# A change to a kernel

A Trainium2 kernel in raw Bass. Each change is traced through the code before it is run; then its result is given, and at the end why.

## The inputs

From the reference program:

~~~python
kernel_name = 'mk_adaln_d4_jaxref_r8_7465a9'
~~~

The reference program's inputs, by name, type and shape:

~~~text
L0_attn_hidden_states: float32 [1, 2048, 128]
L0_attn_w_dec_attn: float32 [128, 128]
L0_attn_w_out: float32 [128, 256]
L0_attn_b_out: float32 [128]
L0_ffn_w_r1: float32 [128, 32]
L0_ffn_b_r1: float32 [32]
L0_ffn_w_r2: float32 [32, 8]
L0_ffn_b_r2: float32 [8]
L0_ffn_w_h1: float32 [128, 32]
L0_ffn_b_h1: float32 [32]
L0_ffn_w_h2: float32 [32, 1]
L0_ffn_b_h2: float32 [1]
L0_ffn_expert_w1: float32 [8, 256, 64]
L0_ffn_expert_b1: float32 [8, 64]
L0_ffn_expert_w2: float32 [8, 64, 384]
L0_ffn_expert_b2: float32 [8, 384]
L0_ffn_w_s1: float32 [256, 64]
L0_ffn_b_s1: float32 [64]
L0_ffn_w_s2: float32 [64, 384]
L0_ffn_b_s2: float32 [384]
L0_ffn_shared_weight: float32 []
L0_ffn_w_f1: float32 [128, 256]
L0_ffn_b_f1: float32 [256]
L0_ffn_w_f2: float32 [256, 128]
L0_ffn_b_f2: float32 [128]
L0_ffn_integration_weight: float32 [128]
L0_ffn_mu: float32 [128]
L0_c: float32 [1, 128]
L0_wmod: float32 [128, 768]
L1_attn_w_qkv: float32 [384, 128]
L1_attn_w_out: float32 [128, 128]
L1_attn_b_out: float32 [128]
L1_attn_proj: float32 [8, 16, 128]
L1_ffn_w_in: float32 [512, 128]
L1_ffn_w_out: float32 [128, 256]
L1_ffn_w1: float32 [512, 128]
L1_ffn_w2: float32 [8, 128, 256]
L1_ffn_wg: float32 [2, 128]
L1_ffn_we: float32 [8, 128]
L1_ffn_gb: float32 [2]
L1_ffn_eb: float32 [8]
L1_c: float32 [1, 128]
L1_wmod: float32 [128, 768]
L2_attn_WQ: float32 [16, 8, 128]
L2_attn_WK: float32 [16, 8, 128]
L2_attn_WV: float32 [16, 8, 128]
L2_attn_WO: float32 [128, 128]
L2_attn_gamma: float32 [128]
L2_attn_beta: float32 [128]
L2_ffn_router_weight: float32 [128, 16]
L2_ffn_gate_up_proj: float32 [16, 128, 128]
L2_ffn_gate_up_proj_bias: float32 [16, 128]
L2_ffn_down_proj: float32 [16, 64, 128]
L2_ffn_down_proj_bias: float32 [16, 128]
L2_c: float32 [1, 128]
L2_wmod: float32 [128, 768]
L3_attn_Wz: float32 [128, 128]
L3_attn_bz: float32 [128]
L3_attn_Wx: float32 [128, 128]
L3_attn_bx: float32 [128]
L3_attn_WB: float32 [128, 16]
L3_attn_bB: float32 [16]
L3_attn_WC: float32 [128, 16]
L3_attn_bC: float32 [16]
L3_attn_Wdt: float32 [128, 128]
L3_attn_bdt: float32 [128]
L3_attn_A_log: float32 [128, 16]
L3_attn_Wout: float32 [128, 128]
L3_attn_bout: float32 [128]
L3_ffn_gate_w: float32 [128, 8]
L3_ffn_w1: float32 [8, 128, 512]
L3_ffn_w3: float32 [8, 128, 512]
L3_ffn_w2: float32 [8, 512, 128]
L3_c: float32 [1, 128]
L3_wmod: float32 [128, 768]
~~~

## The kernel

This version passes the check below. Parts that the changes do not touch are left out, as marked.

~~~python
import numpy as np
import concourse.bass as bass
from concourse import mybir
F32 = mybir.dt.float32
BF16 = mybir.dt.bfloat16
U32 = mybir.dt.uint32
ALU = mybir.AluOpType
ACT = mybir.ActivationFunctionType
AX = mybir.AxisListType
S, D, NT, NC, W = 2048, 128, 16, 4, 512
SPEC = [
    ("c0", [("ident", 128), ("mask", 128), ("mask0", 128), ("block", 128), ("iota", 16), ("ind", 16), ("ccol", 4)]),
    ("a0", [("wdec", 128), ("w1o", 128), ("w2o", 128), ("brow0", 128)]),
    ("f0", [("wr1", 32), ("br1", 1), ("wr2", 8), ("br2", 8), ("wh1", 32), ("bh1", 1), ("wh2", 1), ("bh2", 1),
            ("ew1", 1024), ("eb1", 4), ("ew2", 1536), ("eb2a", 384), ("eb2b", 384), ("ws1", 128), ("bs1", 1),
            ("ws2", 384), ("sw", 1), ("wf1", 256), ("bf1", 2), ("wf2", 256), ("bf2", 1), ("iw", 1), ("mu", 1)]),
    ("l1", [("wv1", 128), ("wo1", 128), ("bo1", 128), ("win", 512), ("wou", 256), ("w11", 512), ("w21", 2048),
            ("wge", 10), ("bge", 10)]),
    ("l2", [("wq", 128), ("wqs", 128), ("wk", 128), ("wks", 128), ("wvr", 1024), ("wo2", 128), ("gam", 1), ("bet", 1),
            ("rw", 16), ("gup", 2048), ("gb", 8), ("ub", 8), ("dwn", 1024), ("dbn", 128)]),
    ("l3", [("wz", 128), ("bz", 1), ("wx", 128), ("bx", 1), ("wbc", 32), ("bbc", 32), ("wdt", 128), ("bdt", 1),
            ("alog", 16), ("wo3", 128), ("bo3", 128), ("gw", 8)]),
]
TEMP = [("wmod", 4 * 768), ("wqkv", 24 * 128), ("proj", 8 * 128)]
GROUP_COLS = {g: sum(n for _, n in items) for g, items in SPEC}
NG = {"L0A": 0, "L0F": 1, "L1A": 2, "L1F": 3, "L2A": 4, "L2F": 5, "L3A": 6, "L3F": 7}
class Tok:
    def __init__(self, key, n, t):
        self.key, self.n, self.t = key, n, t
class Buf:
    def __init__(self, ap, w=()):
        self.ap, self.w = ap, list(w)
class Op:
    def __init__(self, alts, deps, queued=None):
        self.alts, self.deps, self.queued = alts, deps, queued
class Queues:
    ENG = ["PE", "ACT", "DVE", "POOL", "SP"]
    LAT = {"PE": 200, "ACT": 180, "DVE": 150, "POOL": 160, "SP": 0}
    def __init__(self):
        self.items = {e: [] for e in self.ENG}
        self.count = {}
        self.known = {e: {} for e in self.ENG}
        self.free = {e: 0.0 for e in self.ENG}
        self.tset = None
        self.warm = 0.0
    def start(self, alt, deps):
        eng, _, _, tset, _ = alt
# ... lines 48 to 51 left out
    def emit(self, alt, deps):
        eng, fn, cost, tset, dma = alt
# ... lines 54 to 56 left out
        if eng == "PE":
# ... lines 58 to 60 left out
            self.warm += cost + slow
            cost += slow
        need = {}
        for d in deps:
            if self.known[eng].get(d.key, 0) < d.n:
                need[d.key] = max(need.get(d.key, 0), d.n)
        self.known[eng].update(need)
        key, by = (dma, 16) if dma else (eng, 1)
        self.count[key] = self.count.get(key, 0) + by
        self.items[eng].append((sorted(need.items()), fn, key, by))
        self.free[eng] = t + (50 if dma else cost)
        return Tok(key, self.count[key], t + cost + (0 if dma else self.LAT[eng]))
class Slots:
    def __init__(self, bufs):
        self.bufs, self.promised, self.n, self.line = list(bufs), 0, len(bufs), []
    def take(self, k):
        self.bufs.sort(key=lambda b: max([x.t for x in b.w], default=0))
        out, self.bufs = self.bufs[:k], self.bufs[k:]
        return out
    def give(self, b, toks):
        b.w = list(toks)
        self.bufs.append(b)
class Strand:
    def __init__(self, pri, gen):
        self.pri, self.gen, self.value, self.done = pri, gen, None, False
        self.step(None)
    def step(self, val):
        try:
            self.req = self.gen.send(val)
        except StopIteration as e:
            self.done, self.value, self.req = True, e.value, None
def run(queues, streams):
    live = [Strand(pri, g) for pri, g in enumerate(streams)]
    while True:
        live = [s for s in live if not s.done]
        if not live:
            return
        best = None
        for s in live:
            req = s.req
            if isinstance(req, Op):
                alt = min(req.alts, key=lambda a: queues.start(a, req.deps) + a[2])
                k = (queues.start(alt, req.deps), s.pri)
                if best is None or k[0] < best[0][0] - 1 or (abs(k[0] - best[0][0]) <= 1 and k[1] < best[0][1]):
                    best = (k, s, alt)
                continue
            got = None
            if req[0] == "take" and len(req[1].bufs) >= req[2]:
                got = req[1].take(req[2])
            elif req[0] == "reserve":
                if s not in req[1].line:
                    req[1].line.append(s)
                if req[1].line[0] is s and req[1].n - req[1].promised >= req[2]:
                    req[1].line.pop(0)
                    req[1].promised += req[2]
                    got = True
            elif req[0] == "until" and req[1]():
                got = True
            elif req[0] == "spawn":
                got = [Strand(s.pri, g) for g in req[1]]
                live += got
            elif req[0] == "join" and all(x.done for x in req[1]):
                got = [x.value for x in req[1]]
            if got is not None:
                best = (None, s, got)
                break
        assert best is not None, ("stuck", [(s.pri, s.req[0], s.req[2:]) for s in live])
        k, s, what = best
        if k is not None and s.req.queued:
            s.req.queued()
        s.step(what if k is None else queues.emit(what, s.req.deps))
def par(gens, wide):
    todo, out = iter(enumerate(gens)), {}
    def worker():
        for i, g in todo:
            out[i] = yield from g
    hands = yield ("spawn", [worker() for _ in range(wide)])
    yield ("join", hands)
    return [out[i] for i in sorted(out)]
SETS = {"Gelu": ("gelu",), "Tanh": ("exp", "gelu"), "Exp": ("exp", "lnexp"), "Ln": ("lnexp",), "Sqrt": ("sqrt",)}
def width(ap):
    n = 1
    for k in ap.shape[1:]:
        n *= k
    return n
def build(nc, x_d, cs_d, w3_d, pk, temps, out_d):
    from contextlib import ExitStack
    ctx = ExitStack()
    with ctx:
        def sb(name, shape, dt=F32):
            return ctx.enter_context(nc.sbuf_tensor(name, shape, dt))
        Q = Queues()
        G = {g: sb("g_" + g, [128, n]) for g, n in GROUP_COLS.items()}
        V = {}
# ... lines 155 to 159 left out
        xs = sb("xs", [128, NT, D])
# ... lines 161 to 166 left out
        NTILE = 34
        tiles = sb("tiles", [128, NTILE * W])
        CQ = sb("CQ", [128, 16, 128])
        GR = sb("GR", [128, 8, 128])
        mc = sb("mc", [128, 24])
        pc = sb("pc", [128, 64])
        Acol = sb("Acol", [128, 16])
        brow2 = sb("brow2", [128, 128])
        identb = sb("identb", [128, 128], BF16)
        oneb = sb("oneb", [128, W], BF16)
        zerob = sb("zerob", [128, W], BF16)
        gwt = sb("gwt", [128, 128])
        carry2 = sb("carry2", [128, NC, 8])
        carry3 = sb("carry3", [128, NC, 16])
        sm = [sb(f"sm{c}", [128, 620]) for c in range(NC)]
        sm0 = [sb(f"sma{i}", [128, 12]) for i in range(NT)]
        smu = [sb(f"smu{c}", [128, 32], U32) for c in range(NC)]
        ohb_sb = sb("ohb", [128, W], BF16)
        psum = [ctx.enter_context(nc.psum_tensor(f"ps{i}", [128, W], F32)) for i in range(8)]
        PS = Slots([Buf(p[:, :]) for p in psum])
        TL = Slots([Buf(tiles[:, i * W:(i + 1) * W]) for i in range(NTILE)])
        SR = Slots([Buf(s) for s in S_buf])
        MK = Slots([Buf(mask_sb[:, :, :])])
        R3 = Slots([])
        VX = Slots([Buf(v[:, :, :, :]) for v in vext])
        def PEop(fn, cost, deps):
            return Op([("PE", fn, cost, None, None)], deps)
        def MM(chains, deps, passes=4, zero=True):
            cost = 0
            for out, prods in chains:
                cost += sum(passes * width(r) / 2.4 + 3 for _, r in prods)
            def fn(e):
                for out, prods in chains:
                    for i, (l, r) in enumerate(prods):
                        last = e.matmul(out, l, r, start=(i == 0), stop=(i == len(prods) - 1))
                return last
            return PEop(fn, cost, deps)
        def MMadd(prods, deps, stop=False, start=False):
            cost = sum(4 * width(r) / 2.4 + 3 for _, _, r in prods)
            def fn(e):
                for i, (o, l, r) in enumerate(prods):
                    last = e.matmul(o, l, r, start=start and i == 0, stop=stop and i == len(prods) - 1)
                return last
            return PEop(fn, cost, deps)
        def MMsum(prods, deps, left):
            at = []
            def queued():
                at.append(left[0])
                left[0] -= 1
            def fn(e):
                for i, (o, l, r) in enumerate(prods):
                    last = e.matmul(o, l, r, start=at[0] == left[1] and i == 0, stop=at[0] == 1 and i == len(prods) - 1)
                return last
            return Op([("PE", fn, sum(4 * width(r) / 2.4 + 3 for _, _, r in prods), None, None)], deps, queued)
        def TR(pairs, deps):
            def fn(e):
                for o, i in pairs:
                    last = e.transpose(o, i, V["ident"])
                return last
            return PEop(fn, len(pairs) * 107, deps)
        def AC(out, in_, func, deps, bias=0.0, scale=1.0, accum=None):
            f = getattr_act(func)
            def fn(e):
                if accum is not None:
                    return e.activation(out, in_, f, bias=bias, scale=scale, accum_out=accum)
                return e.activation(out, in_, f, bias=bias, scale=scale)
            cost = 70 + width(out) / 1.2 + 93 * (sum(not isinstance(x, float) for x in (bias, scale)) + (accum is not None))
            return Op([("ACT", fn, cost, SETS.get(func), None)], deps)
        def vec(fn, out, deps, eng, n=None, rate=1.0):
            n = n or width(out)
            c = {"DVE": 68 + rate * n / 0.96, "POOL": 120 + n * (3.5 if rate < 1 else 2.15)}
            return Op([(g, fn, c[g], None, None) for g in eng], deps)
        def TS(out, a, s1, s2, op0, op1, deps, eng=("DVE",), rate=1.0):
            if op1 is None:
                return vec(lambda e: e.tensor_scalar(out, a, s1, None, op0), out, deps, eng, rate=rate)
            return vec(lambda e: e.tensor_scalar(out, a, s1, s2, op0, op1), out, deps, eng, rate=rate)
        def TT(out, a, b, op, deps, eng=("DVE",)):
            return vec(lambda e: e.tensor_tensor(out, a, b, op), out, deps, eng)
        def STT(out, a, s, b, op0, op1, deps):
            return vec(lambda e: e.scalar_tensor_tensor(out=out, in0=a, scalar=s, in1=b, op0=op0, op1=op1),
                       out, deps, ("DVE",))
        def CP(out, a, deps, eng=("DVE",)):
            return vec(lambda e: e.tensor_copy(out, a), out, deps, eng)
        def EV(out, a, deps):
            return Op([("ACT", lambda e: e.activation(out, a, ACT.Copy), 60 + width(out) / 1.2, None, None),
                       ("DVE", lambda e: e.tensor_copy(out, a), 68 + width(out) / 0.96, None, None)], deps)
        def RED(out, a, op, deps, negate=False):
            return vec(lambda e: e.tensor_reduce(out, a, AX.X, op, negate=negate), a, deps, ("DVE",))
        def many(fns, n, deps, eng=("DVE",)):
            def fn(e):
                for f in fns:
                    last = f(e)
                return last
            return Op([(g, fn, len(fns) * (70 if g == "DVE" else 120) + n * (1.04 if g == "DVE" else 2.0), None, None)
                       for g in eng], deps)
        def DMA(out, in_, key, deps, size):
            return Op([("SP", lambda e: e.dma_start(out, in_), 2000 + size / 180.0, None, key)], deps)
        BOTH = ("DVE", "POOL")
        take = lambda pool, k=1: ("take", pool, k)
        load = {}
        done = {}
        xt = [None] * NC
        hTt, Vt = [None] * NC, [None] * NC
        L0A_last = []
        c2t, c3t = {}, {}
        def tile4(b):
            return b.rearrange("p (t n) -> p t n", t=4)
        def tl(ap, i):
            return ap[:, i * 128:(i + 1) * 128]
        tbase = {}
        at = 0
# ... lines 278 to 280 left out
        NTEMP = -(-at // W)
        wmod = tiles[:, 0:3072].rearrange("p (l n) -> p l n", l=4)
        wqkv = tiles[0:16, 3072:6144].rearrange("p (h n) -> p h n", h=24)
        proj = tiles[0:16, 6144:7168].rearrange("p (h n) -> p h n", h=8)
        def loads():
            tmp = TL.take(NTEMP)
            xv = x_d.rearrange("a (n p) d -> p (a n) d", p=128)
            load["c0"] = yield DMA(G["c0"][:, :], pk["c0"], "d_c0", [], 128 * 4 * GROUP_COLS["c0"])
            xt[0] = [(yield DMA(xs[:, 0:4, :], xv[:, 0:4, :], "d_x0", [], 1 << 18))]
            load["wmod"] = yield DMA(tiles[:, 0:3072], temps["wmod"], "d_wmod", [], 128 * 4 * 3072)
            load["a0"] = yield DMA(G["a0"][:, :], pk["a0"], "d_a0", [], 128 * 4 * GROUP_COLS["a0"])
            for c in range(1, NC):
                xt[c] = [(yield DMA(xs[:, 4 * c:4 * c + 4, :], xv[:, 4 * c:4 * c + 4, :], f"d_x{c}", [], 1 << 18))]
            load["f0"] = yield DMA(G["f0"][:, :], pk["f0"], "d_f0", [], 128 * 4 * GROUP_COLS["f0"])
            a = yield DMA(tiles[0:16, 3072:6144], temps["wqkv"], "d_wqkv", [], 16 * 4 * 3072)
            b = yield DMA(tiles[0:16, 6144:7168], temps["proj"], "d_proj", [], 16 * 4 * 1024)
            load["qkv"] = [a, b]
            for g in ("l1", "l2", "l3"):
                load[g] = yield DMA(G[g][:, :], pk[g], "d_" + g, [], 128 * 4 * GROUP_COLS[g])
            load["tmp"] = tmp
        def prep():
# ... lines 302 to 305 left out
            a = yield vec(lambda e: e.memset(oneb[:, :], 1.0), oneb[:, :], [], ("DVE",))
            done["oneb"] = a
            a = yield vec(lambda e: e.memset(zerob[:, :], 0.0), zerob[:, :], [], ("DVE",))
            done["zerob"] = a
            done["vones"] = []
            for v in vext:
                a = yield vec(lambda e, v=v: e.memset(v[:, :, :, 16:17], 1.0), v[:, :, :, 16], [], ("POOL",))
                done["vones"].append(a)
            a = yield vec(lambda e: e.memset(pc[:, 0:1], -0.5), pc[:, 0:1], [], ("POOL",))
            done["half"] = a
            a = yield AC(pc[:, 4:8], V["ccol"], "Tanh", [lc], scale=0.5)
            a = yield STT(pc[:, 8:12], pc[:, 4:8], 1.0, V["ccol"], ALU.add, ALU.mult, [a])
            a = yield TS(pc[:, 12:16], pc[:, 8:12], 0.5, None, ALU.mult, None, [a])
            sc = pc[:, 12:16]
            (b,) = yield take(PS)
            t = yield MM([(b.ap[:, 6 * l + s:6 * l + s + 1], [(wmod[:, l, 128 * s:128 * s + 128], sc[:, l:l + 1])])
                          for l in range(4) for s in range(6)], [a, lw] + b.w)
            t2 = yield CP(mc[:, :], b.ap[:, 0:24], [t])
            mc3 = mc[:, :].rearrange("p (l s) -> p l s", l=4)
            t3 = yield TS(mc3[:, :, 1:5:3], mc3[:, :, 1:5:3], 1.0, None, ALU.add, None, [t2])
            done["mc"] = t3
# ... lines 327 to 346 left out
            GA = lambda l: GR[:, l, :]
            GB = lambda l: GR[:, 4 + l, :]
# ... lines 349 to 396 left out
            l3 = load["l3"]
            t1 = yield AC(Acol[:, :], V["alog"], "Exp", [l3])
            t2 = yield TS(Acol[:, :], Acol[:, :], -1.0, None, ALU.mult, None, [t1])
            t3 = yield TS(V["wo3"], V["wo3"], 0.5, None, ALU.mult, None, [l3], BOTH)
            t3 = yield TT(V["wo3"], V["wo3"], GA(3), ALU.mult, [t3, ga], BOTH)
            t4 = yield TT(V["bo3"], V["bo3"], GA(3), ALU.mult, [l3, ga], BOTH)
            t5 = yield TS(V["bz"], V["bz"], 0.5, None, ALU.mult, None, [l3], BOTH)
            done["L3A"] = [t2, t3, t4, t5]
            t6 = yield TS(GB(3), GB(3), 0.5, None, ALU.mult, None, [gb], BOTH)
            done["L3F"] = [t6, l3]
        ring = {}
        def stream3():
            yield ("until", lambda: "l3" in load)
            for c in range(NC):
                for e in range(8):
                    (b,) = yield take(R3)
                    t = yield DMA(b.ap, w3_d[e], b.sem, b.w, 128 * 4 * 1536)
                    ring[c, e] = (b, t)
        def norm(c, k, deps):
            l, half = divmod(k, 2)
            st = sm[c][:, 0:24].rearrange("p (t n) -> p t n", t=4)
            mv = sm[c][:, 24:32].rearrange("p (t n) -> p t n", t=4)
            rs = sm[c][:, 32:36]
            a = yield many([lambda e, i=i: e.bn_stats(st[:, i, :], xs[:, 4 * c + i, :]) for i in range(4)], 512, xt[c])
            a = yield many([lambda e, i=i: e.bn_aggr(mv[:, i, :], st[:, i, :]) for i in range(4)], 104, [a])
            b = yield TS(rs, mv[:, :, 1], 1e-5, None, ALU.add, None, [a], ("POOL",))
            b = yield TT(rs, rs, pc[:, 0:1].broadcast_to([128, 4]), ALU.pow, [b, done["half"]], ("POOL",))
            (xn,) = yield take(TL)
            t = yield many([lambda e, i=i: e.tensor_scalar(tl(xn.ap, i), xs[:, 4 * c + i, :], mv[:, i, 0:1], rs[:, i:i + 1],
                                                           ALU.subtract, ALU.mult) for i in range(4)], 512, [b] + xn.w)
            (p,) = yield take(PS)
            t2 = yield TR([(tl(p.ap, i), tl(xn.ap, i)) for i in range(4)], [t, load["c0"]] + p.w)
            TL.give(xn, [t2])
            if deps is None:
                dst, w = hT0[:, c * W:(c + 1) * W], []
                h = Buf(dst)
            else:
                (h,) = yield take(TL)
                dst, w = h.ap, h.w
            o = 6 * l + 3 * half
            t3 = yield AC(dst, p.ap, "Identity", [t2, done["mc"]] + w, bias=mc[:, o:o + 1], scale=mc[:, o + 1:o + 2])
            PS.give(p, [t3])
            return h, t3, t
        def topk(c, E, lg, t):
            s = sm[c]
            mx = s[:, 100:132].rearrange("p (t n) -> p t n", t=4)
            ix = smu[c][:, :].rearrange("p (t n) -> p t n", t=4)
            ixf = s[:, 132:140].rearrange("p (t n) -> p t n", t=4)
            w = s[:, 140:148].rearrange("p (s t) -> p s t", s=2)
            oh = s[:, 160:160 + 8 * E].rearrange("p (t s n) -> p t s n", t=4, s=2)
            a = yield many([lambda e, i=i: e.max(mx[:, i, :], lg[:, i, :]) for i in range(4)], 4 * E, [t])
            b = yield many([lambda e, i=i: e.max_index(ix[:, i, :], mx[:, i, :], lg[:, i, :]) for i in range(4)], 8 * E, [a])
            b = yield CP(ixf, ix[:, :, 0:2], [b])
            io = V["iota"][:, 0:E].unsqueeze(1).broadcast_to([128, 4, E])
            o0 = yield TT(oh[:, :, 0, :], io, ixf[:, :, 0:1].broadcast_to([128, 4, E]), ALU.is_equal, [b])
            o1 = yield TT(oh[:, :, 1, :], io, ixf[:, :, 1:2].broadcast_to([128, 4, E]), ALU.is_equal, [b])
            a = yield TT(w[:, 1, :], mx[:, :, 1], mx[:, :, 0], ALU.subtract, [a])
            a = yield AC(w[:, 1, :], w[:, 1, :], "Exp", [a])
            d = yield TS(w[:, 0, :], w[:, 1, :], 1.0, None, ALU.add, None, [a])
            d = yield vec(lambda e: e.reciprocal(w[:, 0, :], w[:, 0, :]), w[:, 0, :], [d], ("DVE",))
            d = yield TT(w[:, 1, :], w[:, 1, :], w[:, 0, :], ALU.mult, [d])
            return oh, w, [o0, o1, d]
        def weights(c, E, oh, w, ts):
            s = sm[c]
            se = s[:, 300:300 + 4 * E].rearrange("p (t n) -> p t n", t=4)
            s2 = s[:, 364:364 + 4 * E].rearrange("p (t n) -> p t n", t=4)
            a = yield TT(se, oh[:, :, 0, :], w[:, 0, :].unsqueeze(2).broadcast_to([128, 4, E]), ALU.mult, ts)
            b = yield TT(s2, oh[:, :, 1, :], w[:, 1, :].unsqueeze(2).broadcast_to([128, 4, E]), ALU.mult, ts)
            a = yield TT(se, se, s2, ALU.add, [a, b])
            return se, a
        def project_out(c, a, t, w, ws):
            (p,) = yield take(PS)
            t2 = yield MM([(tl(p.ap, i), [(tl(a, i), w)]) for i in range(4)], t + ws + p.w)
            xc = xs[:, 4 * c:4 * c + 4, :]
            t3 = yield TT(xc, tile4(p.ap), xc, ALU.add, [t2] + xt[c])
            PS.give(p, [t3])
            xt[c] = [t3]
            return t2
# ... lines 475 to 482 left out
        def bias_rows(c, row, t):
            xc = xs[:, 4 * c:4 * c + 4, :]
            a = yield TT(xc, xc, row.unsqueeze(1).broadcast_to([128, 4, 128]), ALU.add, t + xt[c], ("POOL",))
            xt[c] = [a]
        def L0A(c):
# ... lines 488 to 507 left out
            def qtile(i):
# ... lines 509 to 545 left out
                for j0 in range(0, nk, 4):
# ... lines 547 to 552 left out
                    pr = [(tl(PT.ap, j - j0), Vp[:, j, :]) for j in js]
                    def fn(e, pr=pr, first=j0 == 0, fin=js[-1] == nk - 1, o=o):
                        for q, (a, b) in enumerate(pr):
                            x = e.matmul(o, a, b, start=first and q == 0, stop=fin and q == len(pr) - 1)
                        return x
# ... lines 558 to 569 left out
            a = yield TT(tile4(Bt.ap), tile4(Bt.ap), GR[:, 0, :].unsqueeze(1).broadcast_to([128, 4, 128]), ALU.mult,
                         [a, done["G0"]], BOTH)
            xc = xs[:, 4 * c:4 * c + 4, :]
            a = yield TT(xc, xc, tile4(Bt.ap), ALU.add, [a] + xt[c], BOTH)
            TL.give(Bt, [a])
            xt[c] = [a]
            TL.promised -= 8
            L0A_last.append(last + outs)
            if len(L0A_last) == NC:
                after = [t for ts in L0A_last for t in ts]
                for i in range(3):
                    R3.give(Buf(early[:, 3 * i * W:3 * (i + 1) * W]), after)
                    R3.bufs[-1].sem = f"r3_{i}"
                for i in range(9, 16):
                    TL.give(Buf(early[:, i * W:(i + 1) * W]), after)
                TL.n += 7
        def L0F(c):
            (mk,) = yield take(MK)
            yield ("reserve", TL, 23)
            yield ("until", lambda: "f0c" in done and "identb" in done and "gcol" in done)
            lf = load["f0"]
            fc = done["f0c"]
            I, tI, _ = yield from norm(c, 1, [])
            s = sm[c]
            (p,) = yield take(PS)
            t = yield MM([(p.ap[0:32, :], [(V["wr1"], I.ap)])], [tI, lf] + p.w)
# ... lines 596 to 614 left out
            tm = {}
            def mask(k, m):
                if True:
                    (p,) = yield take(PS)
# ... lines 619 to 816 left out
                t = yield TT(tile4(B.ap), tile4(p.ap), V["block"].unsqueeze(1).broadcast_to([128, 4, 128]), ALU.mult, [t] + B.w)
# ... lines 818 to 842 left out
        def L1F(c):
# ... lines 844 to 878 left out
            tse = yield TT(pe, pe, den.unsqueeze(2).broadcast_to([128, 4, 8]), ALU.mult, [t, d])
            def swiglu(wt, j):
                ps = yield take(PS, 2)
                t1 = yield MM([(ps[0].ap, [(wt[:, 128 * j:128 * j + 128], h.ap)])], [th, l1] + ps[0].w)
# ... lines 883 to 904 left out
            PS.give(p, [t])
            def routed(i, tx=t):
                xi = xs[:, 4 * c + i, :]
                for half in range(2):
# ... lines 909 to 998 left out
        def L2F(c):
# ... lines 1000 to 1009 left out
            oh, w, ts = yield from topk(c, 16, lg, t)
            se, tse = yield from weights(c, 16, oh, w, ts)
            (p,) = yield take(PS)
            t = yield TR([(tl(p.ap[0:16, :], i), se[:, i, :]) for i in range(4)], [tse] + p.w)
            (sT,) = yield take(TL)
            tsT = yield EV(sT.ap[0:16, :], p.ap[0:16, :], [t] + sT.w)
            PS.give(p, [tsT])
            wt = done["L2F"]
            (Y,) = yield take(PS)
            def fn(e):
                e.matmul(Y.ap, zerob[0:1, 0:128], zerob[0:1, :], start=True, stop=False)
                for i in range(4):
                    x = e.matmul(tl(Y.ap, i), tl(sT.ap[0:16, :], i), V["dbn"][0:16, :], start=False, stop=False)
                return x
            t = yield PEop(fn, 1100, [tsT, done["zerob"]] + wt + Y.w)
            TL.give(sT, [t])
            gu = V["gup"].rearrange("p (e f a) -> p e f a", e=16, a=2)
            dw = V["dwn"].rearrange("p (k n) -> p k n", k=8)
            tY = t
            def expert(m):
                ps = yield take(PS, 3)
                t1 = yield MM([(ps[0].ap, [(gu[:, 2 * m:2 * m + 2, :, 0], h.ap)])], [th, l2] + ps[0].w)
                t2 = yield MM([(ps[1].ap, [(gu[:, 2 * m:2 * m + 2, :, 1], h.ap)])], [th, l2] + ps[1].w)
                (g, T, u, x) = yield take(TL, 4)
                t3 = yield CP(x.ap.rearrange("p (t a n) -> p t a n", t=4, a=2),
                              se[:, :, 2 * m:2 * m + 2].unsqueeze(3).broadcast_to([128, 4, 2, 64]), [tse] + x.w, BOTH)
                t3 = yield TR([(tl(ps[2].ap, i), tl(x.ap, i)) for i in range(4)], [t3] + ps[2].w)
                TL.give(x, [t3])
                a = yield TS(g.ap, ps[0].ap, V["gb"][:, m:m + 1], 7.0, ALU.add, ALU.min, [t1, l2] + g.w)
                PS.give(ps[0], [a])
                b = yield AC(u.ap, ps[1].ap, "Identity", [t2] + wt + u.w, bias=V["ub"][:, m:m + 1])
                PS.give(ps[1], [b])
                b = yield TS(u.ap, u.ap, -6.0, 8.0, ALU.max, ALU.min, [b], BOTH, rate=0.5)
                a2 = yield AC(T.ap, g.ap, "Tanh", [a] + T.w, scale=0.851)
                b = yield TT(u.ap, u.ap, ps[2].ap, ALU.mult, [b, t3])
                PS.give(ps[2], [b])
                a = yield STT(g.ap, T.ap, 1.0, g.ap, ALU.add, ALU.mult, [a2])
                TL.give(T, [a])
                a = yield TT(g.ap, g.ap, u.ap, ALU.mult, [a, b], BOTH)
                TL.give(u, [a])
                t = yield MMsum([(tl(Y.ap, i), tl(g.ap, i), dw[:, m, :]) for i in range(4)], [a, tY] + wt, left)
                TL.give(g, [t])
                return t2, t
# ... lines 1053 to 1061 left out
        def L3A(c):
# ... lines 1063 to 1119 left out
            TL.give(dx, [x[1] for x in rr])
            t = max((x[2] for x in rr), key=lambda x: x.n)
            t = yield STT(tz.ap, tz.ap, 1.0, Y.ap, ALU.add, ALU.mult, [t, tzt])
            PS.give(Y, [t])
            t = yield from project_out(c, tz.ap, [t], V["wo3"], wt)
            TL.give(tz, [t])
            TL.promised -= 12
        def L3F(c):
            yield ("reserve", TL, 13)
            yield ("until", lambda: "L3F" in done)
            wt = done["L3F"]
            h, th, tx = yield from norm(c, 7, [])
            s = sm[c]
            (p,) = yield take(PS)
            t = yield MM([(p.ap[:, 8 * i:8 * i + 8], [(tl(h.ap, i), V["gw"])]) for i in range(4)], [th] + wt + p.w)
            lg = s[:, 52:84].rearrange("p (t n) -> p t n", t=4)
            t = yield CP(lg, p.ap[:, 0:32].rearrange("p (t n) -> p t n", t=4), [t])
            PS.give(p, [t])
            oh, w, ts = yield from topk(c, 8, lg, t)
            se, tse = yield from weights(c, 8, oh, w, ts)
            (acc,) = yield take(TL)
            tacc = [[] for _ in range(4)]
            def expert(e):
                yield ("until", lambda: (c, e) in ring)
                rb, tr = ring[c, e]
                w1, w3 = rb.ap[:, 0:512], rb.ap[:, 512:1024]
                w2 = rb.ap[:, 1024:1536].rearrange("p (f n) -> p f n", f=4)
                hid, tH = [], []
                for f in range(4):
                    ps = yield take(PS, 2)
                    t1 = yield MM([(ps[0].ap, [(tl(w1, f), h.ap)])], [th, tr] + ps[0].w)
                    t2 = yield MM([(ps[1].ap, [(tl(w3, f), h.ap)])], [th, tr] + ps[1].w)
                    (T, u) = yield take(TL, 2)
                    a = yield AC(T.ap, ps[0].ap, "Tanh", [t1] + T.w, scale=0.5)
                    b = yield EV(u.ap, ps[1].ap, [t2] + u.w)
                    PS.give(ps[1], [b])
                    a = yield STT(T.ap, T.ap, 1.0, ps[0].ap, ALU.add, ALU.mult, [a])
                    PS.give(ps[0], [a])
                    a = yield TT(T.ap, T.ap, u.ap, ALU.mult, [a, b], BOTH)
                    TL.give(u, [a])
                    hid.append(T)
                    tH.append(a)
                (p,) = yield take(PS)
                t = yield MM([(tl(p.ap, i), [(tl(hid[f].ap, i), w2[:, f, :]) for f in range(4)]) for i in range(4)], tH + [tr] + p.w)
                R3.give(rb, [t])
                for q in hid:
                    TL.give(q, [t])
                free = []
                yield ("until", lambda: turn[0] == e)
                for i in range(4):
                    ai = tl(acc.ap, i)
                    if e == 0:
                        tacc[i] = yield TS(ai, tl(p.ap, i), se[:, i, e:e + 1], None, ALU.mult, None, [t, tse] + acc.w)
                    else:
                        tacc[i] = yield STT(ai, tl(p.ap, i), se[:, i, e:e + 1], ai, ALU.mult, ALU.add, [t, tse, tacc[i]])
                    free.append(tacc[i])
                turn[0] += 1
                PS.give(p, free)
                return t2
            turn = [0]
            t2 = yield from par([expert(e) for e in range(8)], 2)
            TL.give(h, t2)
            a = yield TT(tile4(acc.ap), tile4(acc.ap), GR[:, 7, :].unsqueeze(1).broadcast_to([128, 4, 128]), ALU.mult, tacc + wt, BOTH)
            xc = xs[:, 4 * c:4 * c + 4, :]
            a = yield TT(xc, xc, tile4(acc.ap), ALU.add, [a] + xt[c], BOTH)
            TL.give(acc, [a])
            ov = out_d.rearrange("a (n p) d -> p (a n) d", p=128)
            yield DMA(ov[:, 4 * c:4 * c + 4, :], xc, "d_out", [a], 1 << 18)
            TL.promised -= 13
        decay = sb("decay_sb", [128, 1])
        def consts():
            load["decay"] = yield DMA(decay[:, :], pk["decay"], "d_decay", [], 512)
        def chunk(c):
            for layer in (L0A, L0F, L1A, L1F, L2A, L2F, L3A, L3F):
                if layer is L2A:
                    yield ("until", lambda: "decay" in load)
                yield from layer(c)
        run(Q, [chunk(c) for c in range(NC)] + [loads(), prep(), stream3(), consts()])
        sems = {k: ctx.enter_context(nc.semaphore("s_" + k)) for k in Q.count}
        block = ctx.enter_context(nc.Block())
        def play(name, eng):
            for waits, fn, key, by in Q.items[name]:
                for k, n in waits:
                    eng.wait_ge(sems[k], n)
                fn(eng).then_inc(sems[key], by)
        @block.sync
        def _(eng):
            play("SP", eng)
            eng.wait_ge(sems["d_out"], Q.count["d_out"])
        @block.tensor
        def _(eng):
            play("PE", eng)
        @block.scalar
        def _(eng):
            play("ACT", eng)
        @block.vector
        def _(eng):
            play("DVE", eng)
        @block.gpsimd
        def _(eng):
            play("POOL", eng)
FUNCS = {"Sqrt": ACT.Sqrt, "Relu": ACT.Relu, "Gelu": ACT.Gelu, "Tanh": ACT.Tanh, "Exp": ACT.Exp, "Ln": ACT.Ln, "Abs": ACT.Abs, "Identity": ACT.Identity}
def getattr_act(name):
    return FUNCS[name]
def _laid_out(d):
    f = np.float32
    col = lambda a: np.asarray(a, f).reshape(-1, 1)
    rows = lambda a: np.broadcast_to(np.asarray(a, f).reshape(1, -1), (128, np.asarray(a).size))
    A = {k: np.asarray(v) for k, v in d.items()}
    p = np.arange(128)
    out = {}
    out["ident"] = np.eye(128, dtype=f)
    out["mask"] = np.where(p[None, :] < p[:, None], 0.0, -1e30).astype(f)
    m0 = out["mask"].copy()
    m0[0, 0] = 0.0
    out["mask0"] = m0
    out["block"] = (p[None, :] // 32 == p[:, None] // 32).astype(f)
    out["iota"] = np.broadcast_to(np.arange(16, dtype=f), (128, 16))
    out["ind"] = (p[:, None] // 8 == np.arange(16)[None, :]).astype(f)
    out["ccol"] = np.concatenate([col(A[f"L{l}_c"]) for l in range(4)], 1)
    out["wdec"] = A["L0_attn_w_dec_attn"]
    out["w1o"] = A["L0_attn_w_out"][:, :128].T
    out["w2o"] = A["L0_attn_w_out"][:, 128:].T
    out["brow0"] = rows(A["L0_attn_b_out"])
    F = lambda n: A["L0_ffn_" + n]
    out["wr1"], out["br1"], out["wr2"], out["br2"] = F("w_r1"), col(F("b_r1")), F("w_r2"), rows(F("b_r2"))
    out["wh1"], out["bh1"], out["wh2"], out["bh2"] = F("w_h1"), col(F("b_h1")), F("w_h2"), np.broadcast_to(col(F("b_h2")), (128, 1))
    w = F("expert_w1").reshape(8, 2, 128, 64)
    out["ew1"] = w.transpose(2, 1, 0, 3).reshape(128, 1024)
# ... lines 1249 to 1264 left out
    F = lambda n: A["L1_ffn_" + n]
# ... lines 1266 to 1270 left out
    F = lambda n: A["L2_attn_" + n]
# ... lines 1272 to 1278 left out
    F = lambda n: A["L2_ffn_" + n]
# ... lines 1280 to 1285 left out
    F = lambda n: A["L3_attn_" + n]
# ... lines 1287 to 1305 left out
    F = lambda n: A["L3_ffn_" + n]
# ... lines 1307 to 1320 left out
def kernel(**inputs):
# ... lines 1322 to 1325 left out
    ap = {k: nc.dram_tensor(k, a.shape, F32, kind="ExternalInput").ap() for k, a in arrays.items()}
    out = nc.dram_tensor("out", (1, S, D), F32, kind="ExternalOutput").ap()
# ... lines 1328 to 1333 left out
~~~

## The check

Each version is built for the chip and then run in the instruction-level simulator with its race detector on. The run must end, and the outputs must be finite and agree with the reference within bounds. A version can fail by a data race, a semaphore race, a deadlock, NaN or inf, wrong values, a read of memory that it has not written, or a refusal by the build. The simulator fills memory that was never written with NaN and refuses most reads of bytes that still belong to an earlier tile.

## Change 1, to the kernel above

~~~diff
--- before.py
+++ after.py
@@ -8,8 +8,9 @@
 ACT = mybir.ActivationFunctionType
 AX = mybir.AxisListType
 S, D, NT, NC, W = 2048, 128, 16, 4, 512
+NJ = (2 * W + 8 * 127) // 128
 SPEC = [
-    ("c0", [("ident", 128), ("mask", 128), ("mask0", 128), ("block", 128), ("iota", 16), ("ind", 16), ("ccol", 4)]),
+    ("c0", [("ident", 128), ("mask", 128), ("mask0", 128), ("block", 128), ("iota", 16), ("ind", 16), ("ccol", 4), ("pio", 1)]),
     ("a0", [("wdec", 128), ("w1o", 128), ("w2o", 128), ("brow0", 128)]),
     ("f0", [("wr1", 32), ("br1", 1), ("wr2", 8), ("br2", 8), ("wh1", 32), ("bh1", 1), ("wh2", 1), ("bh2", 1),
             ("ew1", 1024), ("eb1", 4), ("ew2", 1536), ("eb2a", 384), ("eb2b", 384), ("ws1", 128), ("bs1", 1),
@@ -68,7 +69,7 @@
         key, by = (dma, 16) if dma else (eng, 1)
         self.count[key] = self.count.get(key, 0) + by
         self.items[eng].append((sorted(need.items()), fn, key, by))
-        self.free[eng] = t + (50 if dma else cost)
+        self.free[eng] = t + (cost if not dma else 1050 if eng == "POOL" else 50)
         return Tok(key, self.count[key], t + cost + (0 if dma else self.LAT[eng]))
 class Slots:
     def __init__(self, bufs):
@@ -174,7 +175,7 @@
         brow2 = sb("brow2", [128, 128])
         identb = sb("identb", [128, 128], BF16)
         oneb = sb("oneb", [128, W], BF16)
-        zerob = sb("zerob", [128, W], BF16)
+        zerob = sb("zerob", [128, 128], BF16)
         gwt = sb("gwt", [128, 128])
         carry2 = sb("carry2", [128, NC, 8])
         carry3 = sb("carry3", [128, NC, 16])
@@ -182,6 +183,12 @@
         sm0 = [sb(f"sma{i}", [128, 12]) for i in range(NT)]
         smu = [sb(f"smu{c}", [128, 32], U32) for c in range(NC)]
         ohb_sb = sb("ohb", [128, W], BF16)
+        trib = sb("trib", [128, 128], BF16)
+        edge = sb("edge", [128, 16])
+        smb = [sb(f"smb{c}", [128, 64], BF16) for c in range(NC)]
+        slot = [sb(f"slot{c}", [128, 24], U32) for c in range(NC)]
+        sx = [nc.dram_tensor(f"sx{c}", (NJ * 128, D), F32, kind="Internal").ap() for c in range(NC)]
+        so = [nc.dram_tensor(f"so{c}", (NJ * 128, D), F32, kind="Internal").ap() for c in range(NC)]
         psum = [ctx.enter_context(nc.psum_tensor(f"ps{i}", [128, W], F32)) for i in range(8)]
         PS = Slots([Buf(p[:, :]) for p in psum])
         TL = Slots([Buf(tiles[:, i * W:(i + 1) * W]) for i in range(NTILE)])
@@ -261,6 +268,12 @@
                        for g in eng], deps)
         def DMA(out, in_, key, deps, size):
             return Op([("SP", lambda e: e.dma_start(out, in_), 2000 + size / 180.0, None, key)], deps)
+        def GATHER(out, rows, ix, key, deps, size):
+            return Op([("POOL", lambda e: e.indirect_dma_start(out, None, rows, bass.IndirectOffsetOnAxis(ap=ix, axis=0)),
+                        3000 + size / 250.0, None, key)], deps)
+        def SCATTER(rows, ix, in_, key, deps, size):
+            return Op([("POOL", lambda e: e.indirect_dma_start(rows, bass.IndirectOffsetOnAxis(ap=ix, axis=0), in_, None),
+                        3000 + size / 250.0, None, key)], deps)
         BOTH = ("DVE", "POOL")
         take = lambda pool, k=1: ("take", pool, k)
         load = {}
@@ -313,6 +326,18 @@
                 done["vones"].append(a)
             a = yield vec(lambda e: e.memset(pc[:, 0:1], -0.5), pc[:, 0:1], [], ("POOL",))
             done["half"] = a
+            a = yield TS(trib[:, :], V["mask"], 0.0, None, ALU.is_lt, None, [lc])
+            a = yield TT(trib[:, :], trib[:, :], V["ident"], ALU.subtract, [a])
+            b = yield TS(edge[:, :], V["iota"], 128.0, None, ALU.mult, None, [lc])
+            done["route"] = [a, b]
+            (z,) = yield take(TL)
+            a = yield vec(lambda e: e.memset(z.ap[:, 0:128], 0.0), z.ap[:, 0:128], z.w, ("DVE",))
+            done["blank"] = []
+            for c in range(NC):
+                t = yield DMA(sx[c].rearrange("(p n) d -> p n d", n=NJ), z.ap[:, 0:128].unsqueeze(1).broadcast_to([128, NJ, 128]),
+                              f"d_z{c}", [a], NJ << 16)
+                done["blank"].append(t)
+            TL.give(z, done["blank"])
             a = yield AC(pc[:, 4:8], V["ccol"], "Tanh", [lc], scale=0.5)
             a = yield STT(pc[:, 8:12], pc[:, 4:8], 1.0, V["ccol"], ALU.add, ALU.mult, [a])
             a = yield TS(pc[:, 12:16], pc[:, 8:12], 0.5, None, ALU.mult, None, [a])
@@ -404,15 +429,7 @@
             done["L3A"] = [t2, t3, t4, t5]
             t6 = yield TS(GB(3), GB(3), 0.5, None, ALU.mult, None, [gb], BOTH)
             done["L3F"] = [t6, l3]
-        ring = {}
-        def stream3():
-            yield ("until", lambda: "l3" in load)
-            for c in range(NC):
-                for e in range(8):
-                    (b,) = yield take(R3)
-                    t = yield DMA(b.ap, w3_d[e], b.sem, b.w, 128 * 4 * 1536)
-                    ring[c, e] = (b, t)
-        def norm(c, k, deps):
+        def norm(c, k, deps, keep=False):
             l, half = divmod(k, 2)
             st = sm[c][:, 0:24].rearrange("p (t n) -> p t n", t=4)
             mv = sm[c][:, 24:32].rearrange("p (t n) -> p t n", t=4)
@@ -426,7 +443,8 @@
                                                            ALU.subtract, ALU.mult) for i in range(4)], 512, [b] + xn.w)
             (p,) = yield take(PS)
             t2 = yield TR([(tl(p.ap, i), tl(xn.ap, i)) for i in range(4)], [t, load["c0"]] + p.w)
-            TL.give(xn, [t2])
+            if not keep:
+                TL.give(xn, [t2])
             if deps is None:
                 dst, w = hT0[:, c * W:(c + 1) * W], []
                 h = Buf(dst)
@@ -436,7 +454,7 @@
             o = 6 * l + 3 * half
             t3 = yield AC(dst, p.ap, "Identity", [t2, done["mc"]] + w, bias=mc[:, o:o + 1], scale=mc[:, o + 1:o + 2])
             PS.give(p, [t3])
-            return h, t3, t
+            return (h, t3, t, xn, t2) if keep else (h, t3, t)
         def topk(c, E, lg, t):
             s = sm[c]
             mx = s[:, 100:132].rearrange("p (t n) -> p t n", t=4)
@@ -577,12 +595,12 @@
             L0A_last.append(last + outs)
             if len(L0A_last) == NC:
                 after = [t for ts in L0A_last for t in ts]
-                for i in range(3):
+                for i in range(4):
                     R3.give(Buf(early[:, 3 * i * W:3 * (i + 1) * W]), after)
                     R3.bufs[-1].sem = f"r3_{i}"
-                for i in range(9, 16):
+                for i in range(12, 16):
                     TL.give(Buf(early[:, i * W:(i + 1) * W]), after)
-                TL.n += 7
+                TL.n += 4
         def L0F(c):
             (mk,) = yield take(MK)
             yield ("reserve", TL, 23)
@@ -1017,11 +1035,11 @@
             wt = done["L2F"]
             (Y,) = yield take(PS)
             def fn(e):
-                e.matmul(Y.ap, zerob[0:1, 0:128], zerob[0:1, :], start=True, stop=False)
+                e.matmul(Y.ap, zerob[0:1, :], oneb[0:1, :], start=True, stop=False)
                 for i in range(4):
                     x = e.matmul(tl(Y.ap, i), tl(sT.ap[0:16, :], i), V["dbn"][0:16, :], start=False, stop=False)
                 return x
-            t = yield PEop(fn, 1100, [tsT, done["zerob"]] + wt + Y.w)
+            t = yield PEop(fn, 1100, [tsT, done["zerob"], done["oneb"]] + wt + Y.w)
             TL.give(sT, [t])
             gu = V["gup"].rearrange("p (e f a) -> p e f a", e=16, a=2)
             dw = V["dwn"].rearrange("p (k n) -> p k n", k=8)
@@ -1124,67 +1142,146 @@
             t = yield from project_out(c, tz.ap, [t], V["wo3"], wt)
             TL.give(tz, [t])
             TL.promised -= 12
+        def places(c, oh, ts):
+            s = sm[c]
+            ohf = s[:, 160:224]
+            a = yield CP(smb[c][:, :], ohf, ts)
+            (p,) = yield take(PS)
+            def fn(e):
+                b = smb[c]
+                e.matmul(p.ap[:, 0:64], trib[:, :], b[:, :], start=True, stop=False)
+                for k in range(1, 8):
+                    e.matmul(p.ap[:, 8 * k:64], oneb[:, 0:128], b[:, 0:64 - 8 * k], start=False, stop=k == 7)
+                for k in range(8):
+                    x = e.matmul(p.ap[:, 64:72], oneb[:, 0:128], b[:, 8 * k:8 * k + 8], start=k == 0, stop=k == 7)
+                return x
+            t = yield PEop(fn, 16 * 64, [a, done["oneb"]] + done["route"] + p.w)
+            more = s[:, 300:332].rearrange("p (e n) -> p e n", e=8)
+            rows, end, first = s[:, 332:340], s[:, 340:348], s[:, 348:356]
+            a = yield TT(more, p.ap[:, 64:72].unsqueeze(2).broadcast_to([128, 8, 4]),
+                         edge[:, 0:4].unsqueeze(1).broadcast_to([128, 8, 4]), ALU.is_gt, [t])
+            a = yield RED(rows, more, ALU.add, [a])
+            a = yield TS(rows, rows, 128.0, None, ALU.mult, None, [a])
+            a = yield vec(lambda e: e.tensor_tensor_scan(end, oneb[:, 0:8], rows, 0.0, ALU.mult, ALU.add), end, [a], ("DVE",))
+            b = yield TT(first, end, rows, ALU.subtract, [a])
+            at = s[:, 364:428].rearrange("p (g n) -> p g n", g=8)
+            b = yield TT(at, p.ap[:, 0:64].rearrange("p (g n) -> p g n", g=8), first.unsqueeze(1).broadcast_to([128, 8, 8]),
+                         ALU.add, [b])
+            PS.give(p, [b])
+            b = yield TT(at, at, ohf.rearrange("p (g n) -> p g n", g=8), ALU.mult, [b])
+            b = yield RED(s[:, 356:364], at, ALU.add, [b])
+            b = yield CP(slot[c][:, 0:8], s[:, 356:364], [b])
+            over = s[:, 490:490 + 8 * NJ].rearrange("p (j n) -> p j n", j=NJ)
+            a = yield TT(over, end.unsqueeze(1).broadcast_to([128, NJ, 8]), edge[:, 0:NJ].unsqueeze(2).broadcast_to([128, NJ, 8]),
+                         ALU.is_le, [a])
+            a = yield RED(s[:, 428:428 + NJ], over, ALU.add, [a])
+            a = yield TS(s[:, 428:428 + NJ], s[:, 428:428 + NJ], 7.0, 128.0, ALU.min, ALU.mult, [a])
+            a = yield TS(slot[c][:, 8:8 + NJ], s[:, 428:428 + NJ], V["pio"], None, ALU.add, None, [a])
+            return b, a
         def L3F(c):
             yield ("reserve", TL, 13)
             yield ("until", lambda: "L3F" in done)
             wt = done["L3F"]
-            h, th, tx = yield from norm(c, 7, [])
+            h, th, tx, xn, txn = yield from norm(c, 7, [], keep=True)
             s = sm[c]
             (p,) = yield take(PS)
             t = yield MM([(p.ap[:, 8 * i:8 * i + 8], [(tl(h.ap, i), V["gw"])]) for i in range(4)], [th] + wt + p.w)
+            TL.give(h, [t])
             lg = s[:, 52:84].rearrange("p (t n) -> p t n", t=4)
             t = yield CP(lg, p.ap[:, 0:32].rearrange("p (t n) -> p t n", t=4), [t])
             PS.give(p, [t])
             oh, w, ts = yield from topk(c, 8, lg, t)
-            se, tse = yield from weights(c, 8, oh, w, ts)
-            (acc,) = yield take(TL)
-            tacc = [[] for _ in range(4)]
-            def expert(e):
-                yield ("until", lambda: (c, e) in ring)
-                rb, tr = ring[c, e]
+            tpl, twx = yield from places(c, oh, ts)
+            ring = {}
+            def stream():
+                for j in range(NJ):
+                    (b,) = yield take(R3)
+                    t = yield GATHER(b.ap, w3_d.rearrange("e p n -> (e p) n"), slot[c][:, 8 + j:9 + j], b.sem, [twx] + b.w, 128 * 4 * 1536)
+                    ring[j] = (b, t)
+            land = yield take(TL, 4)
+            XT, tXT, out = {}, {}, {}
+            def rows():
+                for g in range(8):
+                    t = yield SCATTER(sx[c], slot[c][:, g:g + 1], tl(xn.ap, g // 2), f"d_s{c}", [tpl, tx, done["blank"][c]], 1 << 16)
+                TL.give(xn, [t, txn])
+                for q in range(4):
+                    n = min(4, NJ - 4 * q)
+                    ld = land[q].ap[:, 0:128 * n]
+                    t2 = yield DMA(ld.rearrange("p (j d) -> p j d", j=n),
+                                   sx[c][512 * q:512 * q + 128 * n].rearrange("(j p) d -> p j d", p=128), f"d_l{c}{q}", [t] + land[q].w, n << 16)
+                    land[q].t = t2
+                o = 6 * 3 + 3
+                for q in range(4):
+                    n = min(4, NJ - 4 * q)
+                    (p,) = yield take(PS)
+                    t = yield TR([(tl(p.ap, i), tl(land[q].ap, i)) for i in range(n)], [land[q].t] + p.w)
+                    TL.give(land[q], [t])
+                    (x,) = yield take(TL)
+                    t = yield AC(x.ap[:, 0:128 * n], p.ap[:, 0:128 * n], "Identity", [t, done["mc"]] + x.w,
+                                 bias=mc[:, o:o + 1], scale=mc[:, o + 1:o + 2])
+                    PS.give(p, [t])
+                    XT[q], tXT[q] = x, t
+            left = {q: min(4, NJ - 4 * q) for q in range(4)}
+            hold = {q: [] for q in range(4)}
+            tout = {q: [] for q in range(4)}
+            back = []
+            def expert(j):
+                q, i = divmod(j, 4)
+                yield ("until", lambda: j in ring and q in XT)
+                rb, tr = ring[j]
                 w1, w3 = rb.ap[:, 0:512], rb.ap[:, 512:1024]
                 w2 = rb.ap[:, 1024:1536].rearrange("p (f n) -> p f n", f=4)
-                hid, tH = [], []
-                for f in range(4):
-                    ps = yield take(PS, 2)
-                    t1 = yield MM([(ps[0].ap, [(tl(w1, f), h.ap)])], [th, tr] + ps[0].w)
-                    t2 = yield MM([(ps[1].ap, [(tl(w3, f), h.ap)])], [th, tr] + ps[1].w)
-                    (T, u) = yield take(TL, 2)
-                    a = yield AC(T.ap, ps[0].ap, "Tanh", [t1] + T.w, scale=0.5)
-                    b = yield EV(u.ap, ps[1].ap, [t2] + u.w)
-                    PS.give(ps[1], [b])
-                    a = yield STT(T.ap, T.ap, 1.0, ps[0].ap, ALU.add, ALU.mult, [a])
-                    PS.give(ps[0], [a])
-                    a = yield TT(T.ap, T.ap, u.ap, ALU.mult, [a, b], BOTH)
-                    TL.give(u, [a])
-                    hid.append(T)
-                    tH.append(a)
+                x = tl(XT[q].ap, i)
+                ps = yield take(PS, 2)
+                t1 = yield MM([(tl(ps[0].ap, f), [(tl(w1, f), x)]) for f in range(4)], [tXT[q], tr] + ps[0].w)
+                t2 = yield MM([(tl(ps[1].ap, f), [(tl(w3, f), x)]) for f in range(4)], [tXT[q], tr] + ps[1].w)
+                hold[q].append(t2)
+                if len(hold[q]) == left[q]:
+                    TL.give(XT[q], hold[q])
+                (T,) = yield take(TL)
+                a = yield AC(T.ap, ps[0].ap, "Tanh", [t1] + T.w, scale=0.5)
+                a = yield STT(T.ap, T.ap, 1.0, ps[0].ap, ALU.add, ALU.mult, [a])
+                PS.give(ps[0], [a])
+                a = yield TT(T.ap, T.ap, ps[1].ap, ALU.mult, [a, t2])
+                PS.give(ps[1], [a])
                 (p,) = yield take(PS)
-                t = yield MM([(tl(p.ap, i), [(tl(hid[f].ap, i), w2[:, f, :]) for f in range(4)]) for i in range(4)], tH + [tr] + p.w)
+                t = yield MM([(p.ap[:, 0:128], [(tl(T.ap, f), w2[:, f, :]) for f in range(4)])], [a, tr] + p.w)
                 R3.give(rb, [t])
-                for q in hid:
-                    TL.give(q, [t])
-                free = []
-                yield ("until", lambda: turn[0] == e)
-                for i in range(4):
-                    ai = tl(acc.ap, i)
-                    if e == 0:
-                        tacc[i] = yield TS(ai, tl(p.ap, i), se[:, i, e:e + 1], None, ALU.mult, None, [t, tse] + acc.w)
-                    else:
-                        tacc[i] = yield STT(ai, tl(p.ap, i), se[:, i, e:e + 1], ai, ALU.mult, ALU.add, [t, tse, tacc[i]])
-                    free.append(tacc[i])
-                turn[0] += 1
-                PS.give(p, free)
-                return t2
-            turn = [0]
-            t2 = yield from par([expert(e) for e in range(8)], 2)
-            TL.give(h, t2)
-            a = yield TT(tile4(acc.ap), tile4(acc.ap), GR[:, 7, :].unsqueeze(1).broadcast_to([128, 4, 128]), ALU.mult, tacc + wt, BOTH)
-            xc = xs[:, 4 * c:4 * c + 4, :]
-            a = yield TT(xc, xc, tile4(acc.ap), ALU.add, [a] + xt[c], BOTH)
-            TL.give(acc, [a])
+                TL.give(T, [t])
+                if q not in out:
+                    out[q] = None
+                    (out[q],) = yield take(TL)
+                yield ("until", lambda: out[q] is not None)
+                a = yield TT(tl(out[q].ap, i), p.ap[:, 0:128], GR[:, 7, :], ALU.mult, [t] + wt + out[q].w)
+                PS.give(p, [a])
+                tout[q].append(a)
+                if len(tout[q]) == left[q]:
+                    n = left[q]
+                    t = yield DMA(so[c][512 * q:512 * q + 128 * n].rearrange("(j p) d -> p j d", p=128),
+                                  out[q].ap[:, 0:128 * n].rearrange("p (j d) -> p j d", j=n), f"d_o{c}", tout[q], n << 16)
+                    TL.give(out[q], [t])
+                    back.append(t)
+            feed = yield ("spawn", [stream(), rows()])
+            yield from par([expert(j) for j in range(NJ)], 3)
+            yield ("join", feed)
+            t = max(back, key=lambda x: x.n)
+            r = yield take(TL, 2)
+            for i in range(4):
+                tt = []
+                for k in range(2):
+                    tt.append((yield GATHER(tl(r[k].ap, i), so[c], slot[c][:, 2 * i + k:2 * i + k + 1], f"d_g{c}{i}{k}", [t] + r[k].w, 1 << 16)))
+                back.append(tt)
+            fin = []
+            for i in range(4):
+                xi = xs[:, 4 * c + i, :]
+                a = xt[c]
+                for k in range(2):
+                    a = [(yield STT(xi, tl(r[k].ap, i), w[:, k, i:i + 1], xi, ALU.mult, ALU.add, [back[4 + i][k]] + a))]
+                fin += a
+            for k in range(2):
+                TL.give(r[k], fin)
             ov = out_d.rearrange("a (n p) d -> p (a n) d", p=128)
-            yield DMA(ov[:, 4 * c:4 * c + 4, :], xc, "d_out", [a], 1 << 18)
+            yield DMA(ov[:, 4 * c:4 * c + 4, :], xs[:, 4 * c:4 * c + 4, :], "d_out", fin, 1 << 18)
             TL.promised -= 13
         decay = sb("decay_sb", [128, 1])
         def consts():
@@ -1194,7 +1291,7 @@
                 if layer is L2A:
                     yield ("until", lambda: "decay" in load)
                 yield from layer(c)
-        run(Q, [chunk(c) for c in range(NC)] + [loads(), prep(), stream3(), consts()])
+        run(Q, [chunk(c) for c in range(NC)] + [loads(), prep(), consts()])
         sems = {k: ctx.enter_context(nc.semaphore("s_" + k)) for k in Q.count}
         block = ctx.enter_context(nc.Block())
         def play(name, eng):
@@ -1237,6 +1334,7 @@
     out["iota"] = np.broadcast_to(np.arange(16, dtype=f), (128, 16))
     out["ind"] = (p[:, None] // 8 == np.arange(16)[None, :]).astype(f)
     out["ccol"] = np.concatenate([col(A[f"L{l}_c"]) for l in range(4)], 1)
+    out["pio"] = col(p)
     out["wdec"] = A["L0_attn_w_dec_attn"]
     out["w1o"] = A["L0_attn_w_out"][:, :128].T
     out["w2o"] = A["L0_attn_w_out"][:, 128:].T
~~~

### Trace

1. Hunks in order.
- `NJ = (2*W + 8*127)//128`, and `pio` joins group c0.
- `emit` changes only the modelled free time of a POOL DMA.
- `zerob` shrinks to 128 columns. New: `trib`, `edge`, `smb`, `slot`, and DRAM `sx`, `so`.
- `GATHER` and `SCATTER` go on POOL.
- `prep` writes `trib` and `edge`, and zero-fills `sx` under `d_z{c}`.
- `stream3` goes. `norm` may keep `xn`.
- `early` yields 4 weight buffers and 4 tiles.
- L2F's opening matmul reads `oneb`.
- `places` is new and L3F is rewritten. `pio` is laid out.

2. Is NJ large enough? 1024+1016 = 2040, and 2040//128 = 15. There are 1024 assignments over 8 experts, each rounded up to 128, so at most 15 blocks: 1920 rows. Indices run 0 to 1919, inside `NJ * 128`.

3. What does `trib` hold? `mask` is 0 where column < row, else -1e30. `is_lt 0.0` gives 1 where column >= row, and subtracting `ident` leaves 1 where column > row. As lhsT, out[m] sums k < m: an exclusive rank. Both operands are bf16 and the values are 0 or 1, so fp32 PSUM counts are exact.

4. PSUM flags in `places`. The first matmul starts on columns 0:64. k=1 adds b[:,0:56] to 8:64, and k=7 adds b[:,0:8] to 56:64, so group g receives all lower groups. Then columns 64:72 get `start=k == 0`. Does that destroy the ranks? The Trainium skill's PSUM page says first_mm clears bits for the bank and not data, and no later matmul adds to 0:64. Columns 64:72 overwrite at k=0 and accumulate through k=7. The stop at k=7 names only 56:64; `MMsum` likewise stops on its last slice alone, and the skill gives stop no hardware effect. The ranks survive.

5. Block arithmetic. `edge[:,0:4]` is 0,128,256,384. A chunk has 512 tokens and each picks two different experts, so a count is at most 512 and four comparisons give the ceiling. With counts 130 and 0, rows become 256 and 0. The scan computes 1*state + rows, giving inclusive `end`; `first` is end minus rows. Multiplying `at` by the one-hot and summing selects one slot per group. For block j, the number of ends <= 128j names the expert; past the last block it is 8, clamped to 7. Then 128e + `pio` is at most 1023, a row of `(e p)`.

6. Do scratch ranges collide? `more` 300:332, rows/end/first 332:356, slot floats 356:364, `at` 364:428, block floats 428:443, `over` 490:610. The tile has 620 columns. `w` sits at 140:148 and one-hots at 160:224, both untouched. `slot` uses 0:8 and 8:23 of 24. Earlier layers' hidden uses of `sm` are not visible; the first norm op waits on `xt[c]`, the residual result.

7. Operand legality. `TT(T.ap, T.ap, ps[1].ap)` and the STT with `ps[0]` each have one PSUM tensor. The `more` comparison and the `at` add also have one. POOL DMAs touch SBUF and DRAM only. Offset columns are U32 `[128,1]`, converted by DVE copy or tensor_scalar. Scan inputs lie in SBUF from partition 0.

8. Who writes the constants first? PE waits on `done["oneb"]` and `done["route"]`, and DVE then waits on that PE token, covering `edge` and `oneb`. `pio` arrives with c0, on which DVE already waited through `[lc]`. `done["route"]` precedes `done["L3F"]` in `prep`.

9. Scatter path. Eight scatters wait on `[tpl, tx, done["blank"][c]]`. Index g is 2*tile+choice, and `tl(xn.ap, g // 2)` is that tile. Could the shared `d_s{c}` release early? The only waits are for the last token, 8*16 = 128, which is the full total, so partial completions cannot meet it. Slots are unique, so no two scatters touch one row. The zero fill `(p n) d` covers 128*15 rows and has landed before any scatter. Whether the detector resolves runtime offsets cannot be read here; by real addresses nothing overlaps.

10. Readback. q=0 loads rows 0:512, q=1 512:1024, q=3 1536:1920 with n=3. Each waits on d_s 128 and has its own `d_l{c}{q}`. Transpose and Identity touch exactly n*128 columns, so q=3 never reads column 384 up. Padding rows are zero, giving finite bias columns. `mc` column 21 is the offset `norm` uses for k=7.

11. Experts. j=0 reads x slice 0, j=7 is q=1 i=3, j=14 is q=3 i=2. Gather j waits `b.w`, the prior down-projection, which waited on that buffer's gather, so each `r3_i` has one in flight. `XT[q]` is given back after 4,4,4,3 entries in `hold`. GR[:,7,:] carries the 0.5 from `t6`, and `wt` covers it. Output is multiplied by the gate once, then by `w` in the final STT, matching the old product.

12. Output path. `d_o{c}` has four increments of 16; `max(back, key=lambda x: x.n)` is 64, the total. `so` rows 0:1920 are all written. `back` then holds four tokens, so `back[4+i][k]` is the proper gather token, each with its own `d_g` semaphore. `w` was complete before `places`, whose first DVE op waits on `ts`. Both STTs on xi chain through `a`, and the store waits `fin`, all four tiles.

13. Slots and deadlock. After h is given back, xn plus land is 5 tiles. Later at most 4 land/XT, 3 T and 4 out make 11, and the reserve is 13. `r` comes after the join. PSUM: an expert frees both `ps` before taking p, and p waits only for reserved tiles. Four chunk streams share 4 weight buffers; each held buffer belongs to the chunk's next blocks, and `rows` needs none. `z` in `prep` is unreserved but returned after DMA emission with no blocking yield between. `loads` takes its 14 tiles at construction, ahead of `prep`, so z cannot displace them. The emission order respects every token, so the in-order queues have no cycle.

14. `early`: 4*3 = 12 tile widths, then 12:16, so the regions are disjoint and `TL.n += 4` agrees. Hidden reservations above 38 are not shown; the printed ones reach 23.

15. `zerob`: the L2F matmul is now 0 times `oneb`, still 512 columns of zero, with `done["oneb"]` added. Whether a hidden L3A or L1F line reads `zerob` at width 512 is not visible. SBUF growth is 256+64+512+384+4-768 = 452 bytes per partition; the whole total cannot be formed because of hidden buffers.

16. Weighing. No printed line yields a fault. The riskiest new access is the SP load of `sx[c]` after eight indirect scatters sharing one semaphore, closed by `[t] + land[q].w` with t at the full 128. The remaining doubt is hidden `zerob` uses, space, and detector treatment of indirect writes. The forecast is a pass.

Verdict before the run: it passes the check (chance of passing: 80 in 100).

### Result

The version failed with a semaphore race.

~~~text
SemaphoreRace: Activation (I-5827) waits for semaphore $152 s_d_o1 >= 16, which can be met by SP (I-108) (incremented it to 16) and also by SP (I-110) (incremented it to 32): on hardware the wait may pass after either.
~~~

## Trying a fix

Activation I-5827 waits for 16 on `s_d_o1`; SP I-108 raises it to 16 and SP I-110 to 32. In chunk 1 the change stores each `out[q]` under the shared key `d_o{c}`, then runs `TL.give(out[q], [t])`. The first token counts 16, so a later Activation writer of that tile waits for 16. The second store is not ordered after either that wait or completion of the first store, and its partial increments can help reach 16. Step 12 checked only the final 64. Each store needs its own count, and the gathers of `so` must then wait for all four. A key per `c` and `q` gives this without serialising the stores. `d_s{c}` is waited for only at its total 128, and `d_out` only at its total; the ring keys are reused only after their previous use, so they stay.

~~~diff
--- before.py
+++ after.py
@@ -1259,5 +1259,5 @@
                     n = left[q]
                     t = yield DMA(so[c][512 * q:512 * q + 128 * n].rearrange("(j p) d -> p j d", p=128),
-                                  out[q].ap[:, 0:128 * n].rearrange("p (j d) -> p j d", j=n), f"d_o{c}", tout[q], n << 16)
+                                  out[q].ap[:, 0:128 * n].rearrange("p (j d) -> p j d", j=n), f"d_o{c}{q}", tout[q], n << 16)
                     TL.give(out[q], [t])
                     back.append(t)
@@ -1265,10 +1265,10 @@
             yield from par([expert(j) for j in range(NJ)], 3)
             yield ("join", feed)
-            t = max(back, key=lambda x: x.n)
+            stored = list(back)
             r = yield take(TL, 2)
             for i in range(4):
                 tt = []
                 for k in range(2):
-                    tt.append((yield GATHER(tl(r[k].ap, i), so[c], slot[c][:, 2 * i + k:2 * i + k + 1], f"d_g{c}{i}{k}", [t] + r[k].w, 1 << 16)))
+                    tt.append((yield GATHER(tl(r[k].ap, i), so[c], slot[c][:, 2 * i + k:2 * i + k + 1], f"d_g{c}{i}{k}", stored + r[k].w, 1 << 16)))
                 back.append(tt)
             fin = []
~~~

Each output store now owns one semaphore, raised once to 16, so a reused tile can only be released by its own store. `stored` holds four tokens before gather tokens join `back`, so every row of `so` is covered and `back[4 + i][k]` keeps its index. Twelve semaphores are added, to likely about 103 in all, within the 256 on the core, of which some are reserved. A later fault in the indirect transfers or in hidden lines could still show. Chance of passing: 77 in 100.

The patched version passed the check.

The run confirms that a key per store removes the reported race and that nothing else in the check fails; the patched version was not run on a chip. The patch cures the fault. The gathers still wait for all four stores, as they did through 64; the price is twelve semaphores. The printed lines show no other place to mend.

## Why change 1 failed

The message gives the checker's rule. The Trainium skill's DMA page gives the chip's: two DMAs in flight on one semaphore can fill the count before the first has landed. A chip could be harmed too, because the tile's next writer may overwrite it while the first store still reads it, which puts wrong rows in `so`. Before the change no chunk had such stores: `d_out` tokens were never handed on, and each ring key had one load in flight.

The trace in hindsight. Step 12 missed the fault. What it says of the total holds, but it treated the gathers' wait at 64, from `max(back, key=lambda x: x.n)`, as the only wait on `d_o{c}` and never followed `TL.give(out[q], [t])`, where the tokens at 16, 32 and 48 also leave as slot dependencies. Step 9 had asked the right question for `d_s{c}`, where only the eighth token is kept and the wait is for the full 128; step 12 did not repeat it for the stores.

`Slots.give` keeps the tokens in `b.w`, and the next writer adds them, as in `[t1] + T.w` or `+ x.w`. `emit` puts each into `need[d.key]`, keeping the largest `d.n` per key, unless the engine has already waited that far. So a partial wait could be foreseen from the printed lines. Step 16 then said that no printed line yields a fault, which is false, and ranked the load behind the scatters as the riskiest new access, although the stores were the ones whose intermediate tokens are handed on.

To carry over. When several DMAs that nothing orders share a semaphore, list every place each token goes, tile releases to a pool included. A full-total wait at the final consumer does not protect a buffer released on an intermediate count.
